# A change to a kernel

A Trainium2 kernel in raw Bass. Each change is traced through the code before it is run; then its result is given, and at the end why.

## The inputs

From the reference program:

~~~python
kernel_name = 'mk_sandwich_d1_jaxref_r4_669de5'
~~~

The reference program's inputs, by name, type and shape:

~~~text
L0_attn_x: float32 [1, 4096, 256]
L0_attn_w_qkv: float32 [256, 768]
L0_attn_b_qkv: float32 [768]
L0_attn_w_proj: float32 [256, 256]
L0_attn_b_proj: float32 [256]
L0_ffn_q_proj_w: float32 [128, 256]
L0_ffn_router_w: float32 [48, 128]
L0_ffn_aux_keys: float32 [1024, 128]
L0_ffn_aux_values: float32 [1024, 256]
L0_ffn_reliability_mask: float32 [1024]
L0_ffn_unc_w1: float32 [64, 256]
L0_ffn_unc_b1: float32 [64]
L0_ffn_unc_w2: float32 [1, 64]
L0_ffn_unc_b2: float32 [1]
L0_ffn_gate_w1: float32 []
L0_ffn_gate_bias: float32 []
~~~

## The kernel

This version passes the check below. Parts that the changes do not touch are left out, as marked.

~~~python
from contextlib import ExitStack
import concourse.bass as bass
from concourse import mybir
F32 = mybir.dt.float32
BF16 = mybir.dt.bfloat16
ALU = mybir.AluOpType
ACT = mybir.ActivationFunctionType
AX = mybir.AxisListType
P = 128
CH = 512
EPS = 1e-5
NB = 3
SLOT_Q = [0, 0, 1, 0, 1, 2]
SLOT_K = [0, 1, 0, 2, 1, 0]
TAKEN = -3.0e38
def sandwich_kernel(nc, x, w_qkv, b_qkv, w_proj, b_proj, q_proj_w, router_w, aux_keys, aux_values,
                    reliability_mask, unc_w1, unc_b1, unc_w2, unc_b2, gate_w1, gate_bias, out):
    _, T, C = x.shape
    H = 16
    D = C // H
    NT = T // P
    NC = T // CH
    TPC = CH // P
    CC = C // P
    BOT = q_proj_w.shape[0]
    RD = router_w.shape[0]
    N = aux_keys.shape[0]
    NV = N // P
    F1 = unc_w1.shape[0]
    SCALE = float(D) ** -0.5
    RSQ = float(RD) ** -0.5
    ROWS = 6 * D
    MROWS = 3
    KG = NT // 2
    AHEAD = 2
    PAIRS = NC // 2
    ITS = H * PAIRS
    LEAD = 6
    W3_LOADS = 14
    MASKROW = 64
    assert ROWS == 96 and C == 256 and T == 4096 and BOT == P and RD <= MASKROW and N == 1024
    x_t = x[0].rearrange("(t p) c -> p t c", p=P)
    out_t = out[0].rearrange("(t p) c -> p t c", p=P)
    parts_dram = nc.dram_tensor("qk_parts", (2, 3, C, T), BF16, kind="Internal").ap()
    with ExitStack() as ctx:
        def sb(name, shape, dt=F32):
            return ctx.enter_context(nc.sbuf_tensor(name, shape, dt))
        def sem(name):
            return ctx.enter_context(nc.semaphore(name))
        ps = ctx.enter_context(nc.psum_tensor("ps", [P, 8, CH], F32))
        x_sb = sb("x_sb", [P, NT, C])
        v_all = sb("v_all", [P, NT * C])
        attn = sb("attn", [P, NC * TPC * C + 8 * D])
        work = sb("work", [P, 8192])
        q_raw = sb("q_raw", [P, NB * T // 2])
        k_raw = sb("k_raw", [P, NB * T // 2])
        v_head = sb("v_head", [P, NB, NT, 32])
        o_sb = sb("o_sb", [P, CH])
        ident = sb("ident", [P, P])
        ident_bf = sb("ident_bf", [P, P], BF16)
        sel = sb("sel", [P, 2 * (D + 1)])
        stats = sb("stats", [P, TPC, 6])
        mv = sb("mv", [P, TPC, 2])
        rstd = sb("rstd", [P, TPC])
        veps = sb("veps", [P, TPC])
        hvar = sb("hvar", [P, NT])
        minus_half = sb("minus_half", [P, TPC])
        partial = sb("partial", [P, TPC, 4])
        negmax = sb("negmax", [P, TPC])
        nm_rest = sb("nm_rest", [P, 2, TPC])
        nm_parts = sb("nm_parts", [P, TPC, MROWS], BF16)
        rinv = sb("rinv", [P, TPC, 2])
        lead = sb("lead", [P, 1])
        q_stack = q_raw[:, :].bitcast(BF16).rearrange("p (b t) -> p b t", b=NB)
        k_stack = k_raw[:, :].bitcast(BF16).rearrange("p (b t) -> p b t", b=NB)
        v_rows = v_all[:, :].rearrange("p (t c) -> p t c", c=C)
        xn = work[:, 0:1024].rearrange("p (t c) -> p t c", t=TPC)
        wqkv = work[:, 2048:3584].rearrange("p (k n) -> p k n", k=CC)
        qk_f32 = k_raw[:, 0:4 * CH].rearrange("p (g t) -> p g t", g=4)
        qk_rest = k_raw[:, 4 * CH:8 * CH].rearrange("p (g t) -> p g t", g=4)
# ... lines 81 to 125 left out
        def agg_tile(n):
            return attn_h[:, :, bass.ds(n, 1), :].rearrange("p h a d -> p (h a) d")
# ... lines 128 to 131 left out
        consts = sem("consts")
# ... lines 133 to 136 left out
        pool_own = sem("pool_own")
# ... lines 138 to 154 left out
        max_used = sem("max_used")
        negmax_ready = sem("negmax_ready")
        nmparts_ready = sem("nmparts_ready")
        vhead_ready = sem("vhead_ready")
        pv_done = sem("pv_done")
        o_evac = sem("o_evac")
        comb_ready = sem("comb_ready")
        rinv_done = sem("rinv_done")
        comb_used = sem("comb_used")
        mrow_ready = sem("mrow_ready")
        mrow_done = sem("mrow_done")
        dve_passed = sem("dve_passed")
        pool_passed = sem("pool_passed")
        pe_passed = sem("pe_passed")
        w3_in = sem("w3_in")
        w3_init = sem("w3_init")
        w3_t = sem("w3_t")
        w3_e = sem("w3_e")
        pow_own = sem("pow_own")
        stage_a_ready = sem("stage_a_ready")
# ... lines 175 to 177 left out
        y_psum = sem("y_psum")
# ... lines 179 to 208 left out
        g_a = sem("g_a")
        o_own = sem("o_own")
        o_var = sem("o_var")
        o_rs = sem("o_rs")
        o_pow = sem("o_pow")
        z_ready = sem("z_ready")
        res_ready = sem("res_ready")
        out_done = [sem("out_done0"), sem("out_done1")]
        CREDIT = {exp_done: 2, max_used: 2, pv_done: 4, o_evac: 1, comb_used: 1, nmparts_ready: 1, negmax_ready: 1,
                  res_ready: 4, mrow_ready: 1, mrow_done: 1, y_psum: 1,
                  f_ready: 8, split_done: 4, v_evac: 2, v_ready: 4, aT_psum: 1, hT_psum: 1, y_evac: 2, e_ready: 2, wT_ready: 1,
                  agg_ready: 2, l_ready: 1, agg_psum: 1,
                  wT_psum: 2}
        block = ctx.enter_context(nc.Block())
        @block.sync
        def _(sp):
            for c in range(NC):
                sp.dma_start(x_sb[:, TPC * c:TPC * (c + 1), :], x_t[:, TPC * c:TPC * (c + 1), :]).then_inc(x_in[min(c, 2)], 16)
            with sp.Fori(0, NC) as c:
                for g in range(4):
                    sp.wait_ge(split_done, c * 4 + (g + 1 + CREDIT[split_done]))
                    dst = parts_dram[g // 2, :, (g % 2) * P:(g % 2 + 1) * P, bass.ds(c * CH, CH)]
                    sp.dma_start(dst.rearrange("r f t -> f r t"), qk_part[:, g, :, :]).then_inc(parts_out[g], 16)
            for g in range(4):
                sp.wait_ge(parts_out[g], 16 * (NC + 1))
            def load_stack(h, b):
                for s in range(6):
                    for stack, qk, part in ((k_stack, 1, SLOT_K[s]), (q_stack, 0, SLOT_Q[s])):
                        sp.dma_start(stack[D * s:D * (s + 1), b, 0:T], parts_dram[qk, part, bass.ds(h * D, D), :]
                                     ).then_inc(stack_in[b], 16)
            for b in range(NB):
                load_stack(b, b)
            with sp.Fori(1, H // NB) as r:
                for b in range(NB):
                    sp.wait_ge(pv_done, r * (NB * PAIRS * KG) + ((b - 2) * PAIRS * KG + CREDIT[pv_done]))
                    load_stack(r * NB + b, b)
            sp.wait_ge(pv_done, (H - 3) * PAIRS * KG + CREDIT[pv_done])
            load_stack(H - 1, (H - 1) % NB)
            sp.wait_ge(pv_done, (ITS - PAIRS) * KG + CREDIT[pv_done])
            sp.wait_ge(w3_init, 2)
            for dst, src in (
                (wproj, w_proj.rearrange("(k p) n -> p k n", p=P)),
                (bproj[:, 0, :], b_proj.partition_broadcast(P)),
                (bproj[:, 1, :], b_proj.partition_broadcast(P)),
                (keys, aux_keys.rearrange("(v p) d -> p v d", p=P)),
                (qpw, q_proj_w),
                (routw[0:RD, :], router_w),
# ... lines 256 to 263 left out
            ):
                sp.dma_start(dst, src, allow_slow_non_contiguous=True).then_inc(w3_in, 16)
            with sp.Fori(0, NC // 2) as c2:
                for b in range(2):
                    sp.wait_ge(res_ready, c2 * 2 + (b + 1 + CREDIT[res_ready]))
                    sp.dma_start(out_t[:, bass.ds(c2 * (2 * TPC) + b * TPC, TPC), :], res[b]).then_inc(out_done[b], 16)
            for b in range(2):
                sp.wait_ge(out_done[b], 16 * (NC // 2 + 1))
        @block.gpsimd
        def _(pool):
            pool.dma_start(wqkv, w_qkv.rearrange("(k p) n -> p k n", p=P)).then_inc(wqkv_in, 16)
            pool.dma_start(bqk, b_qkv[0:2 * C].rearrange("(g p) -> p g", p=P), allow_slow_non_contiguous=True).then_inc(w_in, 16)
            for a in range(2):
                pool.dma_start(bv[:, a, :], b_qkv[2 * C:3 * C].partition_broadcast(P)).then_inc(w_in, 16)
            pool.memset(minus_half[:], -0.5).then_inc(consts, 1)
            pool.memset(ident[:], 0.0).then_inc(consts, 1)
            pool.wait_ge(consts, 2)
            pool.affine_select(out=ident[:], in_=ident[:], compare_op=ALU.not_equal, fill=1.0, base=0,
                               pattern=[[-1, P]], channel_multiplier=1).then_inc(consts, 1)
            pool.wait_ge(consts, 3)
            pool.tensor_copy(ident_bf[:], ident[:]).then_inc(consts, 1)
            pool.wait_ge(consts, 4)
            for s, n in CREDIT.items():
                if n:
                    pool.sem_inc(s, n)
            for s in parts_out + out_done:
                pool.sem_inc(s, 16)
            pool.sem_inc(primed, 1)
            def powers(n, own, rs):
                pool.sem_inc(pool_passed, 1)
                pool.tensor_scalar(veps[:, 0:TPC], mv[:, 0:TPC, 1], EPS, None, ALU.add).then_inc(own, 1)
                pool.wait_ge(own, n)
                pool.tensor_tensor(rstd[:, 0:TPC], veps[:, 0:TPC], minus_half[:, 0:TPC], ALU.pow).then_inc(rs, 1)
            def x_powers(c):
                pool.wait_ge(st_done, c + 1)
                powers(c + 1, rstd_own, rstd_done)
            def third_part(c, g):
                pool.wait_ge(two_parts, c * 4 + (g + 1))
                pool.tensor_tensor(qk_part[:, g, 2, :], qk_rest[:, g, :], qk_part[:, g, 1, :],
                                   ALU.subtract).then_inc(split_done, 1)
            x_powers(0)
            x_powers(1)
# ... lines 306 to 308 left out
                x_powers(c + 2)
                third_part(c, 2)
                third_part(c, 3)
            with pool.Fori(NC - 2, NC) as c:
                for g in range(4):
                    third_part(c, g)
            pool.memset(sel[:], 0.0).then_inc(consts, 1)
            pool.memset(o_sb[:], 1.0).then_inc(consts, 1)
            pool.memset(v_head[:], 0.0).then_inc(consts, 1)
            pool.wait_ge(consts, 7)
            pool.memset(k_stack[ROWS:ROWS + MROWS, :, :], 1.0).then_inc(consts, 1)
            pool.wait_ge(consts, 8)
            pool.memset(v_head[:, :, :, D], 1.0).then_inc(consts, 1)
            pool.wait_ge(consts, 9)
            for j in range(4):
                half = sel[:, (j // 2) * (D + 1):(j // 2 + 1) * (D + 1)]
                pool.affine_select(out=half, in_=half, compare_op=ALU.not_equal, fill=1.0, base=-32 * j,
                                   pattern=[[-1, D + 1]], channel_multiplier=1).then_inc(consts, 1)
                pool.wait_ge(consts, 10 + j)
            def copy_v(h, b):
                pool.tensor_copy(v_head[:, b, :, 0:D], v_rows[:, :, bass.ds(h * D, D)]).then_inc(vhead_ready, 1)
            with pool.Fori(0, NC) as c:
                for j in range(2):
                    pool.wait_ge(v_evac, c * 2 + (j + 1 + CREDIT[v_evac]))
                    pair = v_rows[:, bass.ds(c * TPC + 2 * j, 2), :]
                    pool.tensor_tensor(pair, pair, bv, ALU.add).then_inc(v_biased, 1)
            pool.wait_ge(v_biased, 2 * NC)
            copy_v(0, 0)
            def split_max(mi):
                pool.wait_ge(negmax_ready, mi + 1 + CREDIT[negmax_ready])
                pool.wait_ge(mrow_ready, mi + CREDIT[mrow_ready])
                pool.sem_inc(pool_passed, 1)
                pool.tensor_copy(nm_parts[:, :, 0], negmax[:, :]).then_inc(pool_own, 1)
                pool.wait_ge(pool_own, mi * 4 + 1)
                pool.tensor_tensor(nm_rest[:, 0, :], negmax[:, :], nm_parts[:, :, 0], ALU.subtract).then_inc(pool_own, 1)
                pool.wait_ge(pool_own, mi * 4 + 2)
                pool.sem_inc(pool_passed, 1)
                pool.tensor_copy(nm_parts[:, :, 1], nm_rest[:, 0, :]).then_inc(pool_own, 1)
                pool.wait_ge(pool_own, mi * 4 + 3)
                pool.tensor_tensor(nm_rest[:, 1, :], nm_rest[:, 0, :], nm_parts[:, :, 1], ALU.subtract).then_inc(pool_own, 1)
                pool.wait_ge(pool_own, mi * 4 + 4)
                pool.sem_inc(pool_passed, 1)
                pool.tensor_copy(nm_parts[:, :, 2], nm_rest[:, 1, :]).then_inc(nmparts_ready, 1)
            with pool.Fori(0, AHEAD) as c:
                split_max(c)
            with pool.Fori(0, H // NB) as r:
                for b in range(NB):
                    pool.wait_ge(pv_done, r * (NB * PAIRS * KG) + (b * PAIRS * KG + CREDIT[pv_done]))
                    pool.sem_inc(pool_passed, 1)
                    copy_v(r * NB + (b + 1), (b + 1) % NB)
                    with pool.Fori(0, NC) as c:
                        split_max(r * (NB * NC) + c + (b * NC + AHEAD))
            pool.wait_ge(pv_done, (ITS - PAIRS) * KG + CREDIT[pv_done])
            pool.memset(rkT, 0.0).then_inc(w3_init, 1)
            pool.memset(ones, 1.0).then_inc(w3_init, 1)
            with pool.Fori(H * NC - NC + AHEAD, H * NC) as c:
                split_max(c)
            def stage_attn(c):
                pool.wait_ge(aT_psum, c + CREDIT[aT_psum])
                pool.sem_inc(pool_passed, 1)
                for i in range(TPC):
                    last = pool.tensor_copy(stage_a[:, i, :].rearrange("p (h d) -> p h d", h=H),
                                            attn_h[:, :, bass.ds(c * TPC + i, 1), :].rearrange("p h a d -> p (h a) d"))
                last.then_inc(stage_a_ready, 1)
            def block_powers(c):
                for k in range(2):
                    pool.wait_ge(var_ready, c * 2 + (k + 1))
                    powers(c * 2 + (k + 1), pow_own, rs_ready)
            pool.wait_ge(comb_used, ITS - PAIRS + 2 + CREDIT[comb_used])
            stage_attn(0)
            stage_attn(1)
            block_powers(0)
            pool.wait_ge(comb_used, ITS + 1 + CREDIT[comb_used])
            pool.memset(rqT, 0.0).then_inc(w3_init, 1)
            pool.wait_ge(w3_init, 3)
# ... lines 384 to 391 left out
            def result_powers(c, b):
                pool.wait_ge(o_var, c + 1)
                pool.sem_inc(pool_passed, 1)
                pool.tensor_scalar(veps[:, :], o_mv[:, b, :, 1], EPS, None, ALU.add).then_inc(o_pow, 1)
                pool.wait_ge(o_pow, c * 2 + 1)
                pool.tensor_tensor(o_rstd[:, b, :], veps[:, :], minus_half[:, :], ALU.pow).then_inc(o_pow, 1)
                pool.wait_ge(o_pow, c * 2 + 2)
                pool.tensor_tensor(o_shift[:, b, :], o_nmean[:, b, :], o_rstd[:, b, :], ALU.mult).then_inc(o_rs, 1)
            def add_result(c, b, out_count):
                pool.wait_ge(z_ready, c + 1)
                pool.wait_ge(out_done[b % 2], out_count)
                pool.sem_inc(pool_passed, 1)
                pool.tensor_tensor(res[b % 2], o2[b], x_sb[:, bass.ds(c * TPC, TPC), :], ALU.add).then_inc(res_ready, 1)
            result_powers(0, 0)
            with pool.Fori(0, NC // 4 - 1) as c4:
# ... lines 407 to 415 left out
        def _(act):
            act.wait_ge(primed, 1)
            act.activation(lead[:, :], ident[:, 0:1], ACT.Copy)
            def move_xnT(c):
                act.wait_ge(t_ready, c + 1)
                act.activation(xnT[:, bass.ds(c, 1), :, :].rearrange("p a k t -> p (a k) t"), ps[:, 0:2, :],
                               ACT.Copy).then_inc(xnT_ready, 1)
            def evacuate_qk(c, g):
                act.wait_ge(qk_ready, c * 4 + (g + 1))
                act.wait_ge(split_done, c * 4 + (g + 1))
                act.wait_ge(parts_out[g], c * 16 + 16)
                act.activation(qk_f32[:, g, :], ps[:, 2 + g, :], ACT.Identity,
                               bias=bqk[:, g:g + 1]).then_inc(f_ready, 1)
                act.activation(qk_part[:, g, 0, :], ps[:, 2 + g, :], ACT.Identity,
                               bias=bqk[:, g:g + 1]).then_inc(f_ready, 1)
# ... lines 431 to 439 left out
            def copy_xnT(c, b):
                act.wait_ge(v_ready, c * 2 + (CREDIT[v_ready] - 2))
                act.activation(v_src[b], xnT[:, bass.ds(c, 1), :, :].rearrange("p a k t -> p (a k) t"),
                               ACT.Copy).then_inc(vsrc_ready, 1)
            def evacuate_v(c):
                for j in range(2):
                    act.wait_ge(v_ready, c * 2 + (j + 1 + CREDIT[v_ready]))
                    act.activation(v_rows[:, bass.ds(c * TPC + 2 * j, 2), :],
                                   ps[:, 4 + j, :].rearrange("p (a c) -> p a c", a=2), ACT.Copy).then_inc(v_evac, 1)
            copy_xnT(0, 0)
            with act.Fori(0, NC // 2 - 1) as c2:
                for b in range(2):
                    copy_xnT(c2 * 2 + (b + 1), 1 - b)
                    evacuate_v(c2 * 2 + b)
            copy_xnT(NC - 1, 1)
            evacuate_v(NC - 2)
            evacuate_v(NC - 1)
            def move_max_row(b, c, n):
                act.wait_ge(mrow_ready, n + 1 + CREDIT[mrow_ready])
                act.activation(q_stack[ROWS:ROWS + MROWS, b, bass.ds(c * CH, CH)], ps[0:MROWS, 7, :],
                               ACT.Copy).then_inc(mrow_done, 1)
            def exponential(g, i, it):
                if i == 0:
                    act.wait_ge(pv_done, it * KG + (g + 1))
                act.wait_ge(s_ready, it * (4 * KG) + (4 * g + i + 1))
                act.activation(probs[:, g % 4, i, :], ps[:, 4 + i % 2, :], ACT.Exp, scale=SCALE).then_inc(exp_done, 1)
            def move_aT(c):
                act.wait_ge(aT_psum, c + 1 + CREDIT[aT_psum])
                act.wait_ge(y_psum, c * 2 + CREDIT[y_psum])
                act.activation(aT, ps[:, 0:2, :], ACT.Copy).then_inc(aT_ready, 1)
            def attend(it, next_row, move_after={}):
                for g in range(KG):
                    for i in range(4):
                        if g in (8, KG - 1) and i == 2 and next_row:
                            odd = g // (KG - 1)
                            move_max_row(next_row[0], next_row[1] + odd, it * 2 + (2 + odd))
                        if g or i >= 2:
                            exponential(g, i, it)
                    if g in move_after:
                        move_aT(move_after[g])
                if next_row:
                    exponential(0, 0, it + 1)
                    exponential(0, 1, it + 1)
                act.wait_ge(pv_done, it * KG + (KG + CREDIT[pv_done]))
                act.wait_ge(comb_ready, it + 1)
                act.activation(o_sb[:, :], ps[:, 6, :], ACT.Copy).then_inc(o_evac, 1)
            move_max_row(0, 0, 0)
            move_max_row(0, 1, 1)
            exponential(0, 0, 0)
            exponential(0, 1, 0)
            with act.Fori(0, H // NB) as r:
                for b in range(NB):
                    first = r * (NB * PAIRS) + b * PAIRS
                    with act.Fori(0, PAIRS - 1) as j:
                        attend(first + j, (b, j * 2 + 2))
                    attend(first + (PAIRS - 1), ((b + 1) % NB, 0))
            with act.Fori(0, PAIRS - 1) as j:
                attend(j + (H - 1) * PAIRS, (0, j * 2 + 2))
            attend(ITS - 1, None, {5: 0, 12: 1})
            def move_wT(c, i):
                n = c * TPC + i
                act.wait_ge(wT_psum, n + 1 + CREDIT[wT_psum])
                act.wait_ge(agg_psum, n + CREDIT[agg_psum])
                act.activation(wT2, ps[:, 0:2, :], ACT.Copy).then_inc(wT_ready, 1)
            def exponentials(c, i):
                n = c * TPC + i
                act.wait_ge(picked_ready, n + 1)
                act.wait_ge(wT_psum, n - 1 + CREDIT[wT_psum])
                act.activation(wts[i % 2], ps[:, sc_bank[i % 2]:sc_bank[i % 2] + 2, :], ACT.Exp,
                               bias=nbias[:, i:i + 1], scale=RSQ).then_inc(e_ready, 1)
            def stage_block(c):
                act.wait_ge(h_ready, c + 1)
                act.wait_ge(hT_psum, c + CREDIT[hT_psum])
                act.activation(stage_h, v_rows[:, bass.ds(c * TPC, TPC), :], ACT.Copy).then_inc(stage_h_ready, 1)
            def ffn_chunk(c, two_ahead, one_ahead=True):
                act.wait_ge(hT_psum, c + 1 + CREDIT[hT_psum])
                act.activation(hT, ps[:, 0:2, :], ACT.Copy).then_inc(hT_ready, 1)
                act.wait_ge(qy_psum, c + 1)
                act.activation(queryT, ps[:, 4, :], ACT.Copy).then_inc(qy_ready, 1)
                act.wait_ge(rq_psum, c + 1)
                act.activation(rqT[0:RD, :], ps[0:RD, 6, :], ACT.Copy).then_inc(rq_ready, 1)
                act.wait_ge(u_psum, c + 1)
                act.activation(g1T[0:F1, :], ps[0:F1, 7, :], ACT.Gelu, bias=u1b[0:F1, :]).then_inc(u_ready, 1)
# ... lines 523 to 549 left out
        def _(dve):
            def tile_stats(src, n, own, mv_tiles=mv):
                dve.sem_inc(dve_passed, 1)
                for i in range(TPC):
                    last = dve.bn_stats(stats[:, i, :], src(i))
                last.then_inc(own, 1)
                dve.wait_ge(own, n + 1)
                dve.sem_inc(dve_passed, 1)
                for i in range(TPC):
                    last = dve.bn_aggr(mv_tiles[:, i, :], stats[:, i, :])
                return last
            def x_tile(c, i):
                return x_sb[:, bass.ds(c * TPC + i, 1), :].rearrange("p a c -> p (a c)")
            def x_stats(c):
                tile_stats(lambda i: x_tile(c, i), c, st_own).then_inc(st_done, 1)
            def norm_chunk(c):
                dve.wait_ge(rstd_done, c + 1)
                for i in range(TPC):
                    dve.tensor_scalar(xn[:, i, :], x_tile(c, i), mv[:, i, 0:1], rstd[:, i:i + 1],
                                      ALU.subtract, ALU.mult).then_inc(xn_ready, 1)
            def split(c, g):
                f, rest, part = qk_f32[:, g, :], qk_rest[:, g, :], qk_part[:, g, :, :]
                dve.wait_ge(f_ready, c * 8 + (2 * (g + 1) + CREDIT[f_ready]))
                dve.tensor_tensor(rest, f, part[:, 0, :], ALU.subtract).then_inc(split_own, 1)
                dve.wait_ge(split_own, c * 4 + (g + 1))
                dve.tensor_copy(part[:, 1, :], rest).then_inc(two_parts, 1)
# ... lines 576 to 581 left out
            def x_chunk(c, stats_ahead):
                dve.wait_ge(t_ready, c + 1)
                norm_chunk(c + 1)
                split(c, 0)
                split(c, 1)
                if stats_ahead:
                    dve.wait_ge(x_in[2], 16 * (NC - 2))
                    x_stats(c + 2)
                split(c, 2)
                split(c, 3)
# ... lines 592 to 596 left out
            def combine_used(it):
                o = ps[:, 7, 0:64 * TPC].rearrange("p (i e) -> p i e", i=TPC)[:, :, 0:2 * (D + 1)].rearrange(
                    "p i (a d) -> p i a d", a=2)
                dve.wait_ge(comb_ready, it + 1)
                dve.reciprocal(rinv[:, :, :], o[:, :, :, D]).then_inc(rinv_done, 1)
                dve.wait_ge(rinv_done, it + 1)
                dve.tensor_tensor(attn[:, bass.ds(it * (8 * D), 8 * D)].rearrange("p (a i d) -> p i a d", a=2, i=TPC),
                                  o[:, :, :, 0:D], rinv[:, :, :].unsqueeze(3).to_broadcast([P, TPC, 2, D]),
                                  ALU.mult).then_inc(comb_used, 1)
            def row_max(first, pieces, it):
                for p in pieces:
                    k, mi = p % 16, first + p // 16
                    if k == 0:
                        dve.wait_ge(negmax_ready, mi + CREDIT[negmax_ready])
                    dve.wait_ge(m_ready, mi * 16 + (k + 1))
                    dve.tensor_reduce(partial[:, k // 4, k % 4:k % 4 + 1], ps[:, 2 * (k % 2):2 * (k % 2) + 2, :], AX.XY,
                                      ALU.max).then_inc(max_used, 1)
                    if p == LEAD + 3 and it is not None:
                        combine_used(it)
                    if k == 15:
                        dve.wait_ge(max_used, mi * 16 + (16 + CREDIT[max_used]))
                        dve.wait_ge(nmparts_ready, mi + CREDIT[nmparts_ready])
                        dve.tensor_reduce(negmax[:, :], partial[:, :, :], AX.X, ALU.max,
                                          negate=True).then_inc(negmax_ready, 1)
            def h_tile(c, i):
                return v_rows[:, bass.ds(c * TPC + i, 1), :].rearrange("p a c -> p (a c)")
            def project_out(c):
                for j in range(2):
                    dve.wait_ge(y_psum, c * 2 + (j + 1 + CREDIT[y_psum]))
                    dve.tensor_tensor(v_rows[:, bass.ds(c * TPC + 2 * j, 2), :], ps[:, 2 + j, :].rearrange("p (a c) -> p a c", a=2),
                                      bproj, ALU.add).then_inc(y_evac, 1)
            def projected_stats(c):
                dve.wait_ge(y_evac, c * 2 + (2 + CREDIT[y_evac]))
                tile_stats(lambda i: h_tile(c, i), c * 7, y_own).then_inc(var_ready, 1)
            def add_block(c):
                dve.wait_ge(rs_ready, c * 2 + 1)
                for i in range(TPC):
                    last = dve.tensor_scalar(h_tile(c, i), h_tile(c, i), mv[:, i, 0:1], rstd[:, i:i + 1],
                                             ALU.subtract, ALU.mult)
                last.then_inc(y_own, 1)
                dve.wait_ge(y_own, c * 7 + 2)
                xc = x_sb[:, bass.ds(c * TPC, TPC), :]
                dve.tensor_tensor(xc, xc, v_rows[:, bass.ds(c * TPC, TPC), :], ALU.add).then_inc(y_own, 1)
            def block_stats(c):
                dve.wait_ge(y_own, c * 7 + 3)
                tile_stats(lambda i: x_tile(c, i), c * 7 + 3, y_own).then_inc(var_ready, 1)
            def norm_block(c):
                dve.wait_ge(rs_ready, c * 2 + 2)
                for i in range(TPC):
                    last = dve.tensor_scalar(h_tile(c, i), x_tile(c, i), mv[:, i, 0:1], rstd[:, i:i + 1],
                                             ALU.subtract, ALU.mult)
                last.then_inc(h_ready, 1)
            def norm_stats(c):
                dve.wait_ge(h_ready, c + 1)
                tile_stats(lambda i: h_tile(c, i), c * 7 + 4, y_own).then_inc(y_own, 1)
                dve.wait_ge(y_own, c * 7 + 6)
                dve.tensor_copy(hvar[:, bass.ds(c * TPC, TPC)], mv[:, 0:TPC, 1]).then_inc(y_own, 1)
                dve.wait_ge(y_own, c * 7 + 7)
            def take_top(c, i):
                n = c * TPC + i
                sc = ps[:, sc_bank[i % 2]:sc_bank[i % 2] + 2, :]
                dve.wait_ge(sc_psum, n + 1)
                dve.sem_inc(dve_passed, 1)
                dve.max(top8[:, i, :], sc).then_inc(top_ready, 1)
                dve.wait_ge(top_ready, n + 1)
                dve.tensor_scalar(nbias[:, i:i + 1], top8[:, i, 0:1], -RSQ, None, ALU.mult)
                dve.match_replace(picked[i % 2], top8[:, i, :], sc, TAKEN).then_inc(picked_ready, 1)
            def weigh(c, i):
                n = c * TPC + i
                dve.wait_ge(e_ready, n + 1 + CREDIT[e_ready])
                dve.wait_ge(picked_ready, n + 1)
                dve.scalar_tensor_tensor(out=wts_flat[i % 2], in0=picked_flat[i % 2], scalar=TAKEN, in1=wts_flat[i % 2],
                                         op0=ALU.is_equal, op1=ALU.mult,
                                         accum_out=wsum[:, i:i + 1]).then_inc(w_sum, 1)
                dve.wait_ge(w_sum, n + 1)
                dve.reciprocal(wrec[:, i:i + 1], wsum[:, i:i + 1]).then_inc(wr_ready, 1)
            def keep_agg(c, i):
                n = c * TPC + i
                dve.wait_ge(agg_psum, n + 1 + CREDIT[agg_psum])
                dve.wait_ge(wr_ready, n + 1)
                dve.tensor_scalar(agg_tile(n), ps[:, 2 + i % 2, 0:C].rearrange("p (h d) -> p h d", h=H),
                                  wrec[:, i:i + 1], None, ALU.mult).then_inc(agg_ready, 1)
# ... lines 679 to 735 left out
            def step(sem_, n, ins):
                ins.then_inc(sem_, 1)
                dve.wait_ge(sem_, n)
            dve.wait_ge(lv_ready, 1)
            dve.reduce_sum(lvs, lv, axis=AX.X).then_inc(lv_own, 1)
            dve.tensor_scalar(learned, learned, u2b, None, ALU.add).then_inc(g_own, 1)
            dve.wait_ge(lvt_ready, 1)
            dve.tensor_scalar(lvm, ps[:, 2, 0:1], 1.0 / T, 1e-6, ALU.mult, ALU.add).then_inc(g_own, 1)
# ... lines 744 to 747 left out
            dve.wait_ge(g_e, 1)
            dve.tensor_scalar(gtmp, gtmp, 1.0, None, ALU.add).then_inc(g_own, 1)
            dve.wait_ge(g_own, 5)
            dve.reciprocal(gate, gtmp).then_inc(g_own, 1)
# ... lines 752 to 757 left out
            dve.wait_ge(g_e, 2)
            dve.tensor_scalar(gtmp, gtmp, 1.0, None, ALU.add).then_inc(g_own, 1)
            dve.wait_ge(g_own, 9)
            dve.reciprocal(gate, gtmp).then_inc(g_own, 1)
            dve.wait_ge(g_own, 10)
            with dve.Fori(0, NC // 4) as c4:
                for b in range(4):
                    c = c4 * 4 + b
                    own = c4 * 12 + 3 * b
                    dve.wait_ge(res_ready, c4 * 4 + (b - 3 + CREDIT[res_ready]))
                    for i in range(TPC):
                        n = c * TPC + i
# ... lines 770 to 776 left out
                    dve.wait_ge(o_own, own + 3)
                    dve.tensor_scalar(o_nmean[:, b, :], o_mv[:, b, :, 0], -1.0, None, ALU.mult).then_inc(o_var, 1)
        @block.tensor
        def _(pe):
            def transpose_chunk(src, done):
                for i in range(TPC):
                    for k in range(CC):
                        last = pe.transpose(ps[:, k, P * i:P * (i + 1)], src[:, i, P * k:P * (k + 1)], ident[:, :])
                last.then_inc(done, 1)
            def project_qk(c, g):
                if g == 0:
                    pe.wait_ge(xnT_ready, c + 1)
                pe.wait_ge(f_ready, c * 8 + 2 * (g + 1))
                for k in range(CC):
                    last = pe.matmul(ps[:, 2 + g, :], wqkv[:, k, P * g:P * (g + 1)], xnT_block(c, k),
                                     start=(k == 0), stop=(k == CC - 1))
                last.then_inc(qk_ready, 1)
            def xnT_block(c, k):
                return xnT[:, bass.ds(c, 1), k, :].rearrange("p a t -> p (a t)")
            def project_v(c, b, j):
                pe.wait_ge(vsrc_ready, c + 1)
                pe.wait_ge(v_evac, c * 2 + (j + 1))
                for a in range(2):
                    i = 2 * j + a
                    for k in range(CC):
                        last = pe.matmul(ps[:, 4 + j, C * a:C * (a + 1)], v_src[b][:, k, P * i:P * (i + 1)],
                                         wqkv[:, k, 2 * C:3 * C], start=(k == 0), stop=(k == CC - 1))
                last.then_inc(v_ready, 1)
# ... lines 805 to 817 left out
            with pe.Fori(0, NC // 4) as c2:
                for b in range(2):
                    for j in range(2):
                        project_v(c2 * 2 + b, b, j)
            def max_pair(k, mi, b1, c):
                pe.wait_ge(max_used, mi * 16 + (k + 1))
                for e in range(2):
                    last = pe.matmul(ps[:, 2 * (k % 2) + e, :], q_stack[0:ROWS, b1, bass.ds(c * CH + (k // 4) * P, P)],
                                     k_stack[0:ROWS, b1, CH * (2 * (k % 4) + e):CH * (2 * (k % 4) + e + 1)],
                                     start=True, stop=True)
                last.then_inc(m_ready, 1)
            def score(g, i, it, b, j):
                pe.wait_ge(exp_done, it * (4 * KG) + (4 * g + i + 1))
                tile = 2 * g + i % 2
                pe.matmul(ps[:, 4 + i % 2, :], k_stack[0:ROWS + MROWS, b, P * tile:P * (tile + 1)],
                          q_stack[0:ROWS + MROWS, b, bass.ds(j * (2 * CH) + (i // 2) * CH, CH)],
                          start=True, stop=True).then_inc(s_ready, 1)
            def weighted_values(g, it, b):
                pe.wait_ge(exp_done, it * (4 * KG) + (4 * g + 4 + CREDIT[exp_done]))
                if g == 0:
                    pe.wait_ge(o_evac, it + 1)
                for i in range(4):
                    last = pe.matmul(ps[32 * i:32 * i + 32, 6, :], v_head[:, b, 2 * g + i % 2, :], probs[:, g % 4, i, :],
                                     start=(g == 0), stop=(g == KG - 1))
                last.then_inc(pv_done, 1)
            def combine(it):
                pe.wait_ge(o_evac, it + 1)
                pe.wait_ge(comb_used, it + 1)
                for i in range(TPC):
                    last = pe.matmul(ps[:, 7, 64 * i:64 * i + 2 * (D + 1)], o_sb[:, P * i:P * (i + 1)], sel[:, :],
                                     start=True, stop=True)
                last.then_inc(comb_ready, 1)
            def max_row(n, combined):
                pe.wait_ge(nmparts_ready, n + 1 + CREDIT[nmparts_ready])
                pe.wait_ge(mrow_done, n + CREDIT[mrow_done])
                pe.wait_ge(comb_used, combined + CREDIT[comb_used])
                for i in range(TPC):
                    last = pe.matmul(ps[0:MROWS, 7, P * i:P * (i + 1)], nm_parts[:, i, :], ident_bf[:, :],
                                     start=True, stop=True)
                last.then_inc(mrow_ready, 1)
            def first_scores(it, b, j):
                pe.wait_ge(mrow_done, it * 2 + (1 + CREDIT[mrow_done]))
                score(0, 0, it, b, j)
                score(0, 1, it, b, j)
            def attend(it, b, j, ahead, following, extra={}):
                for g in range(KG):
                    if g:
                        score(g, 0, it, b, j)
                        score(g, 1, it, b, j)
                        weighted_values(g - 1, it, b)
                    else:
                        pe.wait_ge(mrow_done, it * 2 + (2 + CREDIT[mrow_done]))
                    score(g, 2, it, b, j)
                    score(g, 3, it, b, j)
                    for p in (LEAD + 2 * g, LEAD + 2 * g + 1):
                        if p // 16 < len(ahead):
                            max_pair(p % 16, it * 2 + (AHEAD + p // 16), *ahead[p // 16])
                    if g == 1:
                        combine(it)
                    if g in (7, KG - 2) and following:
                        max_row(it * 2 + (AHEAD + g // (KG - 2)), it + 1)
                    if g in extra:
                        extra[g]()
                if following:
                    first_scores(it + 1, *following)
                weighted_values(KG - 1, it, b)
            pe.wait_ge(stack_in[0], 16 * 12)
            with pe.Fori(0, AHEAD) as c:
                for k in range(16):
                    max_pair(k, c, 0, c)
                    if k % 4 == 1:
                        project_v(c * 2 + (NC // 2 + k // 8), k // 8, k // 4 % 2)
            max_row(0, 0)
            for k in range(LEAD):
                max_pair(k, AHEAD, 0, AHEAD)
            max_row(1, 0)
            pe.wait_ge(vhead_ready, 1)
            first_scores(0, 0, 0)
            with pe.Fori(0, H // NB) as r:
                for b in range(NB):
                    first = r * (NB * PAIRS) + b * PAIRS
                    b1 = (b + 1) % NB
                    pe.wait_ge(vhead_ready, r * NB + (b + 1))
                    pe.sem_inc(pe_passed, 1)
                    with pe.Fori(0, PAIRS - 2) as j:
                        attend(first + j, b, j, [(b, j * 2 + c) for c in (2, 3, 4)], (b, j + 1))
                    pe.wait_ge(stack_in[b1], (r + 1 + (b + 1) // NB) * (16 * 12))
                    attend(first + (PAIRS - 2), b, PAIRS - 2, [(b, NC - 2), (b, NC - 1), (b1, 0)], (b, PAIRS - 1))
                    attend(first + (PAIRS - 1), b, PAIRS - 1, [(b1, 0), (b1, 1), (b1, 2)], (b1, 0))
            def transpose_weights():
                pe.wait_ge(w3_in, 16 * W3_LOADS)
                pe.wait_ge(max_used, H * NC * 16 + CREDIT[max_used])
                for v in range(NV):
                    pe.transpose(ps[:, v // 4, P * (v % 4):P * (v % 4 + 1)], keys[:, v, :], ident[:, :])
                for k in range(CC):
                    pe.transpose(ps[:, 2, P * k:P * (k + 1)], qpw[:, P * k:P * (k + 1)], ident[:, :])
                    pe.transpose(ps[:, 2, 3 * P + F1 * k:3 * P + F1 * (k + 1)], u1w[0:F1, P * k:P * (k + 1)],
                                 ident[0:F1, 0:F1])
                pe.transpose(ps[:, 2, 2 * P:2 * P + RD], routw[0:RD, :], ident[0:RD, 0:RD]).then_inc(w3_t, 1)
            def route_keys():
                pe.wait_ge(w3_e, 4)
                for a in range(2):
                    last = pe.matmul(ps[0:RD, a, :], routT, keysT[:, CH * a:CH * (a + 1)], start=True, stop=True)
                last.then_inc(w3_t, 1)
            def attn_transpose(c):
                pe.wait_ge(stage_a_ready, c + 1)
                transpose_chunk(stage_a, aT_psum)
            def project_out(c, j):
                pe.wait_ge(aT_ready, c + 1)
                pe.wait_ge(y_evac, c * 2 + (j + 1))
                for a in range(2):
                    i = 2 * j + a
                    for k in range(CC):
                        last = pe.matmul(ps[:, 2 + j, C * a:C * (a + 1)], aT[:, k, P * i:P * (i + 1)], wproj[:, k, :],
                                         start=(k == 0), stop=(k == CC - 1))
                last.then_inc(y_psum, 1)
            def first_transpose():
                pe.wait_ge(w3_e, 6)
                attn_transpose(0)
# ... lines 937 to 945 left out
            def lookup_scores(c, i):
                n = c * TPC + i
                pe.wait_ge(e_ready, n - 1 + CREDIT[e_ready])
                for a in range(2):
                    last = pe.matmul(ps[:, sc_bank[i % 2] + a, :], rqT[0:MASKROW + 1, P * i:P * (i + 1)],
                                     rkT[0:MASKROW + 1, CH * a:CH * (a + 1)], start=True, stop=True)
                last.then_inc(sc_psum, 1)
            def ffn_chunk(c, one_ahead, two_ahead):
# ... lines 954 to 967 left out
                pe.wait_ge(qy_ready, c + 1)
                pe.matmul(ps[0:RD, 6, :], routT, queryT, start=True, stop=True).then_inc(rq_psum, 1)
                pe.wait_ge(rq_ready, c + 1)
                lookup_scores(c, 0)
# ... lines 972 to 1009 left out
            pe.wait_ge(agg_ready, NT + CREDIT[agg_ready])
            pe.matmul(ps[:, 2, 0:1], ones, lvs, start=True, stop=True).then_inc(lvt_ready, 1)
INPUTS = ["L0_attn_x", "L0_attn_w_qkv", "L0_attn_b_qkv", "L0_attn_w_proj", "L0_attn_b_proj", "L0_ffn_q_proj_w",
          "L0_ffn_router_w", "L0_ffn_aux_keys", "L0_ffn_aux_values", "L0_ffn_reliability_mask", "L0_ffn_unc_w1",
          "L0_ffn_unc_b1", "L0_ffn_unc_w2", "L0_ffn_unc_b2", "L0_ffn_gate_w1", "L0_ffn_gate_bias"]
def kernel(**inputs):
# ... lines 1016 to 1020 left out
    for name in INPUTS:
        a = np.ascontiguousarray(inputs[name])
        arrays[name] = a
        args.append(nc.dram_tensor(name, a.shape, mybir.dt.from_np(a.dtype), kind="ExternalInput").ap())
    shape = arrays["L0_attn_x"].shape
    args.append(nc.dram_tensor("out", shape, F32, kind="ExternalOutput").ap())
# ... lines 1027 to 1030 left out
~~~

## The check

Each version is built for the chip and then run in the instruction-level simulator with its race detector on. The run must end, and the outputs must be finite and agree with the reference within bounds. A version can fail by a data race, a semaphore race, a deadlock, NaN or inf, wrong values, a read of memory that it has not written, or a refusal by the build. The simulator fills memory that was never written with NaN and refuses most reads of bytes that still belong to an earlier tile.

## Change 1, to the kernel above

~~~diff
--- before.py
+++ after.py
@@ -42,6 +42,7 @@
     x_t = x[0].rearrange("(t p) c -> p t c", p=P)
     out_t = out[0].rearrange("(t p) c -> p t c", p=P)
     parts_dram = nc.dram_tensor("qk_parts", (2, 3, C, T), BF16, kind="Internal").ap()
+    max_dram = nc.dram_tensor("max_rows", (H * NC, MROWS, CH), BF16, kind="Internal").ap()
     with ExitStack() as ctx:
         def sb(name, shape, dt=F32):
             return ctx.enter_context(nc.sbuf_tensor(name, shape, dt))
@@ -57,7 +58,6 @@
         v_head = sb("v_head", [P, NB, NT, 32])
         o_sb = sb("o_sb", [P, CH])
         ident = sb("ident", [P, P])
-        ident_bf = sb("ident_bf", [P, P], BF16)
         sel = sb("sel", [P, 2 * (D + 1)])
         stats = sb("stats", [P, TPC, 6])
         mv = sb("mv", [P, TPC, 2])
@@ -68,7 +68,7 @@
         partial = sb("partial", [P, TPC, 4])
         negmax = sb("negmax", [P, TPC])
         nm_rest = sb("nm_rest", [P, 2, TPC])
-        nm_parts = sb("nm_parts", [P, TPC, MROWS], BF16)
+        nm_parts = sb("nm_parts", [P, MROWS, TPC], BF16)
         rinv = sb("rinv", [P, TPC, 2])
         lead = sb("lead", [P, 1])
         q_stack = q_raw[:, :].bitcast(BF16).rearrange("p (b t) -> p b t", b=NB)
@@ -161,8 +161,8 @@
         comb_ready = sem("comb_ready")
         rinv_done = sem("rinv_done")
         comb_used = sem("comb_used")
-        mrow_ready = sem("mrow_ready")
-        mrow_done = sem("mrow_done")
+        mrow_out = sem("mrow_out")
+        mrow_done = [sem("mrow_done0"), sem("mrow_done1")]
         dve_passed = sem("dve_passed")
         pool_passed = sem("pool_passed")
         pe_passed = sem("pe_passed")
@@ -215,7 +215,7 @@
         res_ready = sem("res_ready")
         out_done = [sem("out_done0"), sem("out_done1")]
         CREDIT = {exp_done: 2, max_used: 2, pv_done: 4, o_evac: 1, comb_used: 1, nmparts_ready: 1, negmax_ready: 1,
-                  res_ready: 4, mrow_ready: 1, mrow_done: 1, y_psum: 1,
+                  res_ready: 4, mrow_out: 16, y_psum: 1,
                   f_ready: 8, split_done: 4, v_evac: 2, v_ready: 4, aT_psum: 1, hT_psum: 1, y_evac: 2, e_ready: 2, wT_ready: 1,
                   agg_ready: 2, l_ready: 1, agg_psum: 1,
                   wT_psum: 2}
@@ -236,14 +236,39 @@
                     for stack, qk, part in ((k_stack, 1, SLOT_K[s]), (q_stack, 0, SLOT_Q[s])):
                         sp.dma_start(stack[D * s:D * (s + 1), b, 0:T], parts_dram[qk, part, bass.ds(h * D, D), :]
                                      ).then_inc(stack_in[b], 16)
+            def max_row(n, b, c):
+                sp.wait_ge(nmparts_ready, n + 1 + CREDIT[nmparts_ready])
+                rows = max_dram[bass.ds(n, 1), :, :].rearrange("a r t -> (a r) t")
+                sp.dma_start(rows.rearrange("r (i p) -> p (r i)", p=P), nm_parts[:, :, :].rearrange("p r i -> p (r i)"),
+                             allow_slow_non_contiguous=True).then_inc(mrow_out, 16)
+                sp.wait_ge(mrow_out, n * 16 + 16 + CREDIT[mrow_out])
+                sp.dma_start(q_stack[ROWS:ROWS + MROWS, b, CH * c:CH * (c + 1)], rows).then_inc(mrow_done[c % 2], 16)
+            def head_rows(h, b):
+                for c in range(AHEAD, NC):
+                    max_row(h * NC + c, b, c)
+                for c in range(AHEAD):
+                    max_row(h * NC + NC + c, (b + 1) % NB, c)
+            def load_two_on(h, b):
+                sp.wait_ge(pv_done, h * (PAIRS * KG) + CREDIT[pv_done])
+                load_stack(h + 2, (b + 2) % NB)
             for b in range(NB):
                 load_stack(b, b)
-            with sp.Fori(1, H // NB) as r:
+            for c in range(AHEAD):
+                max_row(c, 0, c)
+            head_rows(0, 0)
+            for b in (1, 2):
+                load_two_on(b, b)
+                head_rows(b, b)
+            with sp.Fori(1, H // NB - 1) as r:
                 for b in range(NB):
-                    sp.wait_ge(pv_done, r * (NB * PAIRS * KG) + ((b - 2) * PAIRS * KG + CREDIT[pv_done]))
-                    load_stack(r * NB + b, b)
-            sp.wait_ge(pv_done, (H - 3) * PAIRS * KG + CREDIT[pv_done])
-            load_stack(H - 1, (H - 1) % NB)
+                    load_two_on(r * NB + b, b)
+                    head_rows(r * NB + b, b)
+            for h in (H - 4, H - 3):
+                load_two_on(h, h % NB)
+                head_rows(h, h % NB)
+            head_rows(H - 2, (H - 2) % NB)
+            for c in range(AHEAD, NC):
+                max_row((H - 1) * NC + c, (H - 1) % NB, c)
             sp.wait_ge(pv_done, (ITS - PAIRS) * KG + CREDIT[pv_done])
             sp.wait_ge(w3_init, 2)
             for dst, src in (
@@ -281,8 +306,6 @@
             pool.affine_select(out=ident[:], in_=ident[:], compare_op=ALU.not_equal, fill=1.0, base=0,
                                pattern=[[-1, P]], channel_multiplier=1).then_inc(consts, 1)
             pool.wait_ge(consts, 3)
-            pool.tensor_copy(ident_bf[:], ident[:]).then_inc(consts, 1)
-            pool.wait_ge(consts, 4)
             for s, n in CREDIT.items():
                 if n:
                     pool.sem_inc(s, n)
@@ -315,16 +338,16 @@
             pool.memset(sel[:], 0.0).then_inc(consts, 1)
             pool.memset(o_sb[:], 1.0).then_inc(consts, 1)
             pool.memset(v_head[:], 0.0).then_inc(consts, 1)
+            pool.wait_ge(consts, 6)
+            pool.memset(k_stack[ROWS:ROWS + MROWS, :, :], 1.0).then_inc(consts, 1)
             pool.wait_ge(consts, 7)
-            pool.memset(k_stack[ROWS:ROWS + MROWS, :, :], 1.0).then_inc(consts, 1)
+            pool.memset(v_head[:, :, :, D], 1.0).then_inc(consts, 1)
             pool.wait_ge(consts, 8)
-            pool.memset(v_head[:, :, :, D], 1.0).then_inc(consts, 1)
-            pool.wait_ge(consts, 9)
             for j in range(4):
                 half = sel[:, (j // 2) * (D + 1):(j // 2 + 1) * (D + 1)]
                 pool.affine_select(out=half, in_=half, compare_op=ALU.not_equal, fill=1.0, base=-32 * j,
                                    pattern=[[-1, D + 1]], channel_multiplier=1).then_inc(consts, 1)
-                pool.wait_ge(consts, 10 + j)
+                pool.wait_ge(consts, 9 + j)
             def copy_v(h, b):
                 pool.tensor_copy(v_head[:, b, :, 0:D], v_rows[:, :, bass.ds(h * D, D)]).then_inc(vhead_ready, 1)
             with pool.Fori(0, NC) as c:
@@ -336,19 +359,19 @@
             copy_v(0, 0)
             def split_max(mi):
                 pool.wait_ge(negmax_ready, mi + 1 + CREDIT[negmax_ready])
-                pool.wait_ge(mrow_ready, mi + CREDIT[mrow_ready])
+                pool.wait_ge(mrow_out, mi * 16 + CREDIT[mrow_out])
                 pool.sem_inc(pool_passed, 1)
-                pool.tensor_copy(nm_parts[:, :, 0], negmax[:, :]).then_inc(pool_own, 1)
+                pool.tensor_copy(nm_parts[:, 0, :], negmax[:, :]).then_inc(pool_own, 1)
                 pool.wait_ge(pool_own, mi * 4 + 1)
-                pool.tensor_tensor(nm_rest[:, 0, :], negmax[:, :], nm_parts[:, :, 0], ALU.subtract).then_inc(pool_own, 1)
+                pool.tensor_tensor(nm_rest[:, 0, :], negmax[:, :], nm_parts[:, 0, :], ALU.subtract).then_inc(pool_own, 1)
                 pool.wait_ge(pool_own, mi * 4 + 2)
                 pool.sem_inc(pool_passed, 1)
-                pool.tensor_copy(nm_parts[:, :, 1], nm_rest[:, 0, :]).then_inc(pool_own, 1)
+                pool.tensor_copy(nm_parts[:, 1, :], nm_rest[:, 0, :]).then_inc(pool_own, 1)
                 pool.wait_ge(pool_own, mi * 4 + 3)
-                pool.tensor_tensor(nm_rest[:, 1, :], nm_rest[:, 0, :], nm_parts[:, :, 1], ALU.subtract).then_inc(pool_own, 1)
+                pool.tensor_tensor(nm_rest[:, 1, :], nm_rest[:, 0, :], nm_parts[:, 1, :], ALU.subtract).then_inc(pool_own, 1)
                 pool.wait_ge(pool_own, mi * 4 + 4)
                 pool.sem_inc(pool_passed, 1)
-                pool.tensor_copy(nm_parts[:, :, 2], nm_rest[:, 1, :]).then_inc(nmparts_ready, 1)
+                pool.tensor_copy(nm_parts[:, 2, :], nm_rest[:, 1, :]).then_inc(nmparts_ready, 1)
             with pool.Fori(0, AHEAD) as c:
                 split_max(c)
             with pool.Fori(0, H // NB) as r:
@@ -454,10 +477,6 @@
             copy_xnT(NC - 1, 1)
             evacuate_v(NC - 2)
             evacuate_v(NC - 1)
-            def move_max_row(b, c, n):
-                act.wait_ge(mrow_ready, n + 1 + CREDIT[mrow_ready])
-                act.activation(q_stack[ROWS:ROWS + MROWS, b, bass.ds(c * CH, CH)], ps[0:MROWS, 7, :],
-                               ACT.Copy).then_inc(mrow_done, 1)
             def exponential(g, i, it):
                 if i == 0:
                     act.wait_ge(pv_done, it * KG + (g + 1))
@@ -467,35 +486,24 @@
                 act.wait_ge(aT_psum, c + 1 + CREDIT[aT_psum])
                 act.wait_ge(y_psum, c * 2 + CREDIT[y_psum])
                 act.activation(aT, ps[:, 0:2, :], ACT.Copy).then_inc(aT_ready, 1)
-            def attend(it, next_row, move_after={}):
+            def attend(it, following, move_after={}):
                 for g in range(KG):
                     for i in range(4):
-                        if g in (8, KG - 1) and i == 2 and next_row:
-                            odd = g // (KG - 1)
-                            move_max_row(next_row[0], next_row[1] + odd, it * 2 + (2 + odd))
                         if g or i >= 2:
                             exponential(g, i, it)
                     if g in move_after:
                         move_aT(move_after[g])
-                if next_row:
+                if following:
                     exponential(0, 0, it + 1)
                     exponential(0, 1, it + 1)
                 act.wait_ge(pv_done, it * KG + (KG + CREDIT[pv_done]))
                 act.wait_ge(comb_ready, it + 1)
                 act.activation(o_sb[:, :], ps[:, 6, :], ACT.Copy).then_inc(o_evac, 1)
-            move_max_row(0, 0, 0)
-            move_max_row(0, 1, 1)
             exponential(0, 0, 0)
             exponential(0, 1, 0)
-            with act.Fori(0, H // NB) as r:
-                for b in range(NB):
-                    first = r * (NB * PAIRS) + b * PAIRS
-                    with act.Fori(0, PAIRS - 1) as j:
-                        attend(first + j, (b, j * 2 + 2))
-                    attend(first + (PAIRS - 1), ((b + 1) % NB, 0))
-            with act.Fori(0, PAIRS - 1) as j:
-                attend(j + (H - 1) * PAIRS, (0, j * 2 + 2))
-            attend(ITS - 1, None, {5: 0, 12: 1})
+            with act.Fori(0, ITS - 1) as it:
+                attend(it, True)
+            attend(ITS - 1, False, {5: 0, 12: 1})
             def move_wT(c, i):
                 n = c * TPC + i
                 act.wait_ge(wT_psum, n + 1 + CREDIT[wT_psum])
@@ -847,16 +855,8 @@
                     last = pe.matmul(ps[:, 7, 64 * i:64 * i + 2 * (D + 1)], o_sb[:, P * i:P * (i + 1)], sel[:, :],
                                      start=True, stop=True)
                 last.then_inc(comb_ready, 1)
-            def max_row(n, combined):
-                pe.wait_ge(nmparts_ready, n + 1 + CREDIT[nmparts_ready])
-                pe.wait_ge(mrow_done, n + CREDIT[mrow_done])
-                pe.wait_ge(comb_used, combined + CREDIT[comb_used])
-                for i in range(TPC):
-                    last = pe.matmul(ps[0:MROWS, 7, P * i:P * (i + 1)], nm_parts[:, i, :], ident_bf[:, :],
-                                     start=True, stop=True)
-                last.then_inc(mrow_ready, 1)
             def first_scores(it, b, j):
-                pe.wait_ge(mrow_done, it * 2 + (1 + CREDIT[mrow_done]))
+                pe.wait_ge(mrow_done[0], it * 16 + 16)
                 score(0, 0, it, b, j)
                 score(0, 1, it, b, j)
             def attend(it, b, j, ahead, following, extra={}):
@@ -866,7 +866,7 @@
                         score(g, 1, it, b, j)
                         weighted_values(g - 1, it, b)
                     else:
-                        pe.wait_ge(mrow_done, it * 2 + (2 + CREDIT[mrow_done]))
+                        pe.wait_ge(mrow_done[1], it * 16 + 16)
                     score(g, 2, it, b, j)
                     score(g, 3, it, b, j)
                     for p in (LEAD + 2 * g, LEAD + 2 * g + 1):
@@ -874,8 +874,6 @@
                             max_pair(p % 16, it * 2 + (AHEAD + p // 16), *ahead[p // 16])
                     if g == 1:
                         combine(it)
-                    if g in (7, KG - 2) and following:
-                        max_row(it * 2 + (AHEAD + g // (KG - 2)), it + 1)
                     if g in extra:
                         extra[g]()
                 if following:
@@ -887,10 +885,8 @@
                     max_pair(k, c, 0, c)
                     if k % 4 == 1:
                         project_v(c * 2 + (NC // 2 + k // 8), k // 8, k // 4 % 2)
-            max_row(0, 0)
             for k in range(LEAD):
                 max_pair(k, AHEAD, 0, AHEAD)
-            max_row(1, 0)
             pe.wait_ge(vhead_ready, 1)
             first_scores(0, 0, 0)
             with pe.Fori(0, H // NB) as r:
~~~

### Trace

1. The hunks in order.
 - Adds DRAM tensor `max_dram` (128 x 3 x 512, BF16).
 - Drops `ident_bf`. `nm_parts` becomes [P, MROWS, TPC].
 - Semaphores `mrow_ready` and `mrow_done` become `mrow_out` and the pair `mrow_done[0..1]`.
 - CREDIT gets `mrow_out: 16`; the two old entries go.
 - SP: new `max_row`, `head_rows`, `load_two_on`, and a rewritten stack-loading schedule.
 - GpSimd: `consts` is renumbered, and `split_max` uses the new layout and waits on `mrow_out`.
 - ACT: `move_max_row` goes, and the attend loops become one `Fori(0, ITS - 1)`.
 - PE: `max_row` (bank 7) goes; scores wait on `mrow_done[0]` and `mrow_done[1]`.

2. Numbers: NC=8, PAIRS=4, KG=16, H=16, ITS=64, NB=3, TPC=4. There are 128 max rows.

3. Are the new operands legal and in the right token order? `rows` is [3, 512]. In "r (i p) -> p (r i)", r has stride 512 and i has stride 128 with count 4. Since 4*128=512, they merge to 12 steps of 128, giving [128, 12]. The source `nm_parts` as "p (r i)" is 12 contiguous elements. Element (p, r, i) goes to row r, token 128i+p, which is where the old matmul put it (`ps[0:MROWS, 7, P*i:P*(i+1)]`). The first DMA is SBUF to DRAM and the second DRAM to SBUF, and both are BF16, so there is no cast on an SP queue. Two-byte runs give 1536 descriptors, about 96 per engine. That is far below the Trainium skill's limit of 65,535 (DMA: Bandwidth & Descriptors), and the non-contiguous flag is given. Each destination element is named once.

4. Does SP produce all rows once, in order, into the right buffers? Rows 0 and 1 go to buffer 0. `head_rows(0,0)` gives 2..7 in buffer 0, then 8 and 9 in buffer 1. Heads 1 and 2 follow, then r=1..3 covers heads 3..11, then 12 and 13, then `head_rows(14, 2)`: 114..119 in buffer 2, 120 and 121 in buffer 0. The tail is 122..127 in buffer 0. The total is 128. Loads: 0..2 first, `load_two_on(1)` loads head 3 into buffer 0, `(2)` head 4 into buffer 1, the loop 5..13, and the tail 14 and 15. All 16 are loaded once.

5. Does a stack load overwrite a live buffer? `load_two_on(h, b)` waits for `h * (PAIRS * KG)` plus credit, so heads 0..h-1 have finished; it writes the buffer of head h-1. For h=1 the wait is 64+4. The old code waited `(3r+b-2)*64` plus credit for head 3r+b, the same point. No conflict.

6. Is a row written while its buffer's old row is read? Row 8h+8 goes to the buffer last used by head h-2. SP has already waited for heads ≤h-1 in `load_two_on(h)`. For head 15's row 120, `load_two_on(13)` covered heads ≤12, and head 12 is the last user of buffer 0. Phase A's use of these bytes is behind the `parts_out` waits: the last split, DVE and GpSimd steps precede `split_done`, which precedes those DMAs.

7. Can two DMAs in flight share `mrow_out`? DMA n increments 16; SP waits `n * 16 + 16 + 16` before doing anything more, so DMA n+1 starts after the full count. Including credit, n=0 waits for 32 and n=127 for 2064. The wait also orders the `max_dram` write before its read, as the skill requires of dependent DMAs. `split_max(mi)` waits `mi * 16` + 16: mi=0 needs only the credit, and mi=1 needs 32, row 0 fully out. Thus `nm_parts` is rewritten after it was read. The credit precedes SP's first increment because SP waits for `nmparts_ready` from GpSimd.

8. Can two DMAs in flight share `mrow_done`? SP does not wait for the inbound DMA. The skill warns that a partial count of a later DMA can satisfy an earlier wait. Row 2it+2 (the next even row) needs max pairs p=6..15 with first=2it+2, issued inside `attend(it)`, after `first_scores(it)` waited `mrow_done[0] >= it*16+16`. So all even DMAs up to it had landed. The chain is PE `m_ready`, DVE `negmax_ready`, GpSimd `nmparts_ready`, SP. Row 2it+3 needs p=16..31, after the g=0 wait on `mrow_done[1]`. For it=0, row 2 needs k=6..15 after `first_scores(0)`. At it=62, row 127 needs p up to 31, after both waits. One semaphore for both parities would have failed here; the split by `c % 2` closes it. Scores i=0,1 read chunk 2j and i=2,3 chunk 2j+1, matching the parity.

9. Could the new schedule deadlock? `first_scores(it+1)` needs row 2it+2, whose last pair PE issues at g=4 of `attend(it)`. DVE needs `combine(it)` at g=1, also earlier. Row 2it+3 finishes at g=12 and is needed at g=0 of the next. SP's blocking wait before head h's rows is pv_done for head h-1, which GpSimd's own splits of those rows also wait for. At the tail SP issues rows up to 127 before the w3 loads, while `transpose_weights` waits both `w3_in` and all `max_used`; row 127's pairs come before it, and GpSimd's two `w3_init` memsets precede its last splits. No cycle shows.

10. Which orders hung on the removed steps? `mrow_done` used to come from ACT, so it also ordered ACT's last `evacuate_v` (banks 4, 5) before PE's first scores in those banks. Now the order needs another path: PE still waits `vhead_ready` 1, from `copy_v(0, 0)`, behind `v_biased` 2*NC and every `v_evac`. That closes it. The k_stack ones and the `sel` writes also lie before `copy_v` behind `consts` waits. ACT's first `probs` write is ordered by `s_ready`, from a matmul after all projections. Bank 7 now has only `combine` and DVE, with the `comb_used` wait kept.

11. `consts`: 3 before priming; sel, o_sb, v_head make 6; k_stack 7; ones 8; selects 9..12 with waits `9 + j`. These are consistent. ACT's `ident` read follows `primed`, behind count 3. Uses of `consts` or `ident_bf` in omitted lines cannot be seen.

12. ACT's flat loop covers it=0..62, then 63: 15*4+3=63 trips as before, and nothing left in the body depends on the buffer. `nm_parts` is filled in all three parts before `nmparts_ready`, and GpSimd waits `pool_own` between dependent steps, so the last copy follows the reads it needs.

13. Weighing: the riskiest new access is the unawaited inbound row DMA into `q_stack`, sharing `mrow_done` with its successor. It is closed by `pe.wait_ge(mrow_done[0], it * 16 + 16)` and its twin standing before the max pairs that release the next row of the same parity. No fault was found in printed lines; what remains is the builder's view of the two-byte DMA and the omitted lines. The forecast is a pass.

Verdict before the run: it passes the check (chance of passing: 86 in 100).

### Result

The version passed the check. It also gave the right result on a Trainium2 chip.

## Why change 1 passed

A near version failed with a semaphore race:

~~~text
SemaphoreRace: SP (I-148) increments semaphore 144:mrow_done from 32 to 48 and is not ordered after PE (I-4172)'s wait for it >= 32, which can be met by SP (I-144) (incremented it to 32) and also by this update: on hardware the wait may pass after either.
~~~

From that version to this one:

~~~diff
--- before.py
+++ after.py
@@ -163,5 +163,5 @@
         comb_used = sem("comb_used")
         mrow_out = sem("mrow_out")
-        mrow_done = sem("mrow_done")
+        mrow_done = [sem("mrow_done0"), sem("mrow_done1")]
         dve_passed = sem("dve_passed")
         pool_passed = sem("pool_passed")
@@ -216,5 +216,5 @@
         out_done = [sem("out_done0"), sem("out_done1")]
         CREDIT = {exp_done: 2, max_used: 2, pv_done: 4, o_evac: 1, comb_used: 1, nmparts_ready: 1, negmax_ready: 1,
-                  res_ready: 4, mrow_out: 16, mrow_done: 16, y_psum: 1,
+                  res_ready: 4, mrow_out: 16, y_psum: 1,
                   f_ready: 8, split_done: 4, v_evac: 2, v_ready: 4, aT_psum: 1, hT_psum: 1, y_evac: 2, e_ready: 2, wT_ready: 1,
                   agg_ready: 2, l_ready: 1, agg_psum: 1,
@@ -243,5 +243,5 @@
                              allow_slow_non_contiguous=True).then_inc(mrow_out, 16)
                 sp.wait_ge(mrow_out, n * 16 + 16 + CREDIT[mrow_out])
-                sp.dma_start(q_stack[ROWS:ROWS + MROWS, b, CH * c:CH * (c + 1)], rows).then_inc(mrow_done, 16)
+                sp.dma_start(q_stack[ROWS:ROWS + MROWS, b, CH * c:CH * (c + 1)], rows).then_inc(mrow_done[c % 2], 16)
             def head_rows(h, b):
                 for c in range(AHEAD, NC):
@@ -857,5 +857,5 @@
                 last.then_inc(comb_ready, 1)
             def first_scores(it, b, j):
-                pe.wait_ge(mrow_done, it * 32 + (16 + CREDIT[mrow_done]))
+                pe.wait_ge(mrow_done[0], it * 16 + 16)
                 score(0, 0, it, b, j)
                 score(0, 1, it, b, j)
@@ -867,5 +867,5 @@
                         weighted_values(g - 1, it, b)
                     else:
-                        pe.wait_ge(mrow_done, it * 32 + (32 + CREDIT[mrow_done]))
+                        pe.wait_ge(mrow_done[1], it * 16 + 16)
                     score(g, 2, it, b, j)
                     score(g, 3, it, b, j)
~~~

The row's second DMA is never awaited by SP, so it could most easily have broken there. In the near version one `mrow_done` served all rows. The credit made it 16, row 0 raised it to 32 and row 1 to 48. The wait in `first_scores(0)` was 0*32+16+16 = 32. Row 1's max pairs are issued before that wait, so nothing orders its increment after it, and SP does not await row 0's second DMA, so nothing orders it after row 0's increment either. That matches the message's "from 32 to 48"; the PE wait it names is this one, since every other printed wait on `mrow_done` asks for 48 or more.

This version posts to `mrow_done[c % 2]` and PE waits `it * 16 + 16` on each. The next increment of the even semaphore is row 2it+2, and its pairs p=6..15 are issued in `attend(it)` after `first_scores(it)`. Row 2it+3 needs p=16..31, issued after the g=0 wait on `mrow_done[1]`. The chain runs through `m_ready`, `negmax_ready` and `nmparts_ready` to SP, so each wait precedes the next increment it could see.

The rule is in the message, and the Trainium skill's DMA page says the same: two DMAs in flight on one semaphore can fill each other's count. The near version was not shown run on a chip.

The trace in hindsight. Step 8 decided it; it also foresaw the near version's fault: "One semaphore for both parities would have failed here". Its chain and numbers recount correctly, as do the 64+4 of step 5, 2064 of step 7 and 63 trips of step 12.

Step 10's "Bank 7 now has only `combine` and DVE" is false for the whole kernel: ACT reads it later in `act.activation(g1T[0:F1, :], ps[0:F1, 7, :], ACT.Gelu`. It holds for the attention loop, which is what the step needed.

Steps 8 and 9 rest partly on left-out PE lines for the last head; step 6 on left-out buffer views. The pass settles step 13's doubt about the builder and the two-byte DMA, and step 11's about unseen uses of `ident_bf`.

To carry over. When a row's hand-over moves from an engine to unawaited DMAs, check for each consumer wait that the next DMA on that same semaphore cannot be issued until the wait has passed or the increments it counts have all arrived; if it can, give the in-flight DMAs separate semaphores.
